# A change to a kernel

A Trainium2 kernel in raw Bass. Each change is traced through the code before it is run; then its result is given, and at the end why.

## The inputs

From the reference program:

~~~python
kernel_name = 'mk_early_fusion_d2_tok_img1024_r4_685913'
~~~

The reference program's inputs, by name, type and shape:

~~~text
x: float32 [16, 3, 96, 96]
txt: float32 [16, 128, 256]
L0_tok_cls_token: float32 [1, 1, 256]
L0_tok_cls_pos_embedding: float32 [1, 1, 256]
L0_tok_ln1_g: float32 [768]
L0_tok_ln1_b: float32 [768]
L0_tok_W: float32 [768, 256]
L0_tok_bias: float32 [256]
L0_tok_ln2_g: float32 [256]
L0_tok_ln2_b: float32 [256]
L0_attn_W_in: float32 [256, 560]
L0_attn_b_in: float32 [560]
L0_attn_A_log: float32 [16]
L0_attn_W_out: float32 [256, 256]
L0_attn_b_out: float32 [256]
L0_ffn_macro_w: float32 [256, 4]
L0_ffn_micro_w: float32 [4, 256, 2]
L0_ffn_gate_w: float32 [8, 256, 512]
L0_ffn_up_w: float32 [8, 256, 512]
L0_ffn_down_w: float32 [8, 512, 256]
L1_attn_Wq: float32 [256, 256]
L1_attn_bq: float32 [256]
L1_attn_Wk: float32 [256, 256]
L1_attn_bk: float32 [256]
L1_attn_Wv: float32 [256, 256]
L1_attn_bv: float32 [256]
L1_attn_Wf: float32 [256, 256]
L1_attn_bf: float32 [256]
L1_ffn_w1: float32 [4, 256, 1024]
L1_ffn_b1: float32 [4, 1024]
L1_ffn_w2: float32 [4, 1024, 256]
L1_ffn_b2: float32 [4, 256]
L1_ffn_wr: float32 [256, 4]
L1_ffn_br: float32 [4]
~~~

## The kernel

This version passes the check below. Parts that the changes do not touch are left out, as marked.

~~~python
from contextlib import ExitStack
import numpy as np
import concourse.bass as bass
from concourse import mybir
F32 = mybir.dt.float32
BF16 = mybir.dt.bfloat16
F16 = mybir.dt.float16
I32 = mybir.dt.int32
U32 = mybir.dt.uint32
ALU = mybir.AluOpType
ACT = mybir.ActivationFunctionType
AX = mybir.AxisListType.X
AXS = [mybir.AxisListType.X, mybir.AxisListType.XY]
P = 128
BATCH, TEXT, D = 16, 128, 256
GRID, PATCH, CH = 6, 16, 3
IMG = GRID * GRID + 1
SEQ = IMG + TEXT
PDIM = PATCH * PATCH * CH
PC = PDIM // P
KC = D // P
PER = 3
IT = -(-BATCH // PER)
IROWS = PER * IMG
IPAD = 112
LAST = BATCH - PER * (IT - 1)
NT = BATCH + IT
PB = IT * PER
NS = 16
SG = 3
SB = PB // SG
EPS = 1e-5
G0, E0, F0 = 4, 2, 512
SLOT0 = (BATCH * SEQ + G0 * (P - 1)) // P
W0N = 2 * KC * F0 + (F0 // P) * D
E1, F1, TOPK = 4, 1024, 2
SLOT1 = (TOPK * BATCH * SEQ + E1 * (P - 1)) // P
HF = F1 // F0
W1N = KC * F1 + (F1 // P) * D
W1W = E1 * W1N
PAY0 = D + E0
PAY1 = D + E1
TOKENS = NT * P
DUMP = 2 * TOKENS
RUNS = [(0, 6, P), (6, 6, P), (12, 4, P), (BATCH, IT - 1, IROWS), (NT - 1, 1, LAST * IMG)]
CW = 1024
NFULL = -(-BATCH * SEQ // P)
NCST = 3 * P + NT + 4 * NT + 4 * NFULL + SLOT1 + NT + TOPK * NT + 3
NCOL = 22
NWS = KC * (96 + D + D + 12)
XW0 = G0 * E0 * W0N
STOP = 5
# ... lines 53 to 59 stand in the diff
    return n + n % 2
class Region:
    def __init__(self, t, words, at=0):
        self.t, self.words, self.at = t, words, at
    def take(self, shape, dt=F32):
        n = int(np.prod(shape))
        words = n if dt not in (BF16, F16) else ceil_even(n) // 2
        assert self.at + words <= self.words, (self.at, words, self.words)
        ap = self.t[:, self.at:self.at + words]
        self.at += ceil_even(words)
        if dt != F32:
            ap = ap.bitcast(dt)
        if len(shape) == 1:
            return ap
        names = "abcdef"[:len(shape)]
        kw = {c: s for c, s in zip(names[1:], shape[1:])}
        return ap.rearrange(f"p ({' '.join(names)}) -> p {' '.join(names)}", **kw)
class Chain:
    def __init__(self, eng, sem):
        self.eng, self.sem, self.n, self.loop = eng, sem, 0, None
    def link(self, ins):
        ins.then_inc(self.sem, 1)
        if self.loop is None:
            self.n += 1
            self.eng.wait_ge(self.sem, self.n)
        else:
            self.loop[1] += 1
            self.eng.wait_ge(self.sem, self.loop[0] * self.loop[2] + (self.n + self.loop[1]))
    def begin(self, i, per):
        self.loop = [i, 0, per]
    def end(self, trips):
        assert self.loop[1] == self.loop[2], self.loop
        self.n += trips * self.loop[2]
        self.loop = None
C_BANKS = (7, 0)
Y_BANKS = (6, 7, 0)
def tile_rows(t):
    return P if t < BATCH else IROWS if t < NT - 1 else LAST * IMG
def token_tiles(eng, body, pair_of=None):
    with eng.Fori(0, BATCH // 2) as i:
        if pair_of is not None:
            pair_of[0] = i
        body(2 * i, P, 0)
        body(2 * i + 1, P, 1)
    with eng.Fori(0, (IT - 2) // 2) as j:
        body(BATCH + 2 * j, IROWS, 0)
        body(BATCH + 1 + 2 * j, IROWS, 1)
    body(NT - 2, IROWS, 0)
    body(NT - 1, LAST * IMG, 1)
def pipelined(eng, n, body):
    pairs = (n - 3) // 2
    body(0, 0, 0)
    body(1, 1, 0)
    with eng.Fori(1, 1 + pairs) as j:
        body(2 * j, 0, j)
        body(2 * j + 1, 1, j)
    for i in range(2 + 2 * pairs, n):
        body(i, i % 2, i // 2)
def known(i, value):
    return isinstance(i, int) and i == value
def batch_cols(view, t, rows):
    if rows == P:
        return view[:, :, bass.ds(t * SEQ + IMG, TEXT)]
    nb = rows // IMG
    part = view[:, :, bass.ds((t - BATCH) * (PER * SEQ), PER * SEQ)]
    return part.rearrange("p k (b s) -> p k b s", s=SEQ)[:, :, 0:nb, 0:IMG]
def wait_from(eng, sem, value):
    if isinstance(value, int) and value <= 0:
        return
    eng.wait_ge(sem, value)
def build(nc, txt, patches, wtok, cols, rows_a, consts, pe_table, wsmall, w0, wattn, rows_f, w1, wsmall1,
          b1rows, b2rows, out, stop=99):
    with ExitStack() as ctx:
        def sb(name, shape, dt=F32):
            return ctx.enter_context(nc.sbuf_tensor(name, shape, dt))
        def sem(name):
            return ctx.enter_context(nc.semaphore(name))
        h = sb("h", [P, NT, D])
        XW, YW = G0 * E0 * W0N, 16900
        X = sb("X", [P, XW])
        Y = sb("Y", [P, YW])
        stage = sb("stage", [P, 2, CW])
# ... lines 142 to 196 left out
        pt = ry.take([IT, PDIM])
# ... lines 198 to 203 left out
        rows = ry.take([6, D])
        r_g2, r_b2, r_tb, r_cls, r_cpos, r_bout = (rows[:, i, :] for i in range(6))
# ... lines 206 to 227 left out
        end = Region(X, XW, XW - (NSM1 + 2 * (F1 // P) * E1 + 2 * E1 * D))
# ... lines 229 to 236 left out
        XE = XW - (NSM1 + 2 * (F1 // P) * E1 + 2 * E1 * D)
        rx = Region(X, XE)
        wq, wk, wv, wf = (rx.take([KC, D]) for _ in range(4))
        tab = X[:, 4 * KC * D:NATT]
        k_cos, k_sin, k_nsin = (tab[:, i * SEQ:(i + 1) * SEQ] for i in range(3))
        k_maskA, k_maskB = tab[:, 3 * SEQ:3 * SEQ + P], tab[:, 3 * SEQ + P:4 * SEQ + P]
        rx.at = ceil_even(NATT)
        rowsF = rx.take([2, D])
        xnF = rx.take([2, D])
        xTi = rx.take([KC, PB * IMG])
        xTb = rx.take([2, KC, SEQ])
        qkT = rx.take([2, 2, KC, SEQ])
        qT, kT = qkT[:, :, 0], qkT[:, :, 1]
        tcos = rx.take([2, KC, SEQ])
        tsin = rx.take([2, KC, SEQ])
        vb = rx.take([2, 2, D])
        sA1, sB1 = rx.take([P]), rx.take([SEQ])
        pA, pB = rx.take([P]), rx.take([SEQ])
        pT1, pT2 = rx.take([SEQ]), rx.take([SEQ - P])
        oTb = rx.take([KC, P])
        oTi = rx.take([KC, PB * IMG])
        nmax, smax, psum_, rsum = (rx.take([2]) for _ in range(4))
        rg = Region(X, XE)
        b1b = rg.take([E1 * F1])
        early = Region(X, XE, rg.at)
        inrow1, intile1 = early.take([TOPK * NT, P], BF16), early.take([TOPK * NT, 3, SLOT1], BF16)
        back1 = rg.take([NT, D])
        mid1 = rg.take([2, F0])
        assert early.at <= rg.at
        pay1 = rg.take([NT, PAY1])
        back0 = pay1.rearrange("p t n -> p (t n)")[:, 0:NT * D].rearrange("p (t n) -> p t n", t=NT)
        wall1 = rg.take([SLOT1])
        x2G = rg.take([2, KC, P])
        x1in = rg.take([2, PAY1])
        y1buf = rg.take([2, D])
        x1h, x1l = rg.take([2, KC, P], F16), rg.take([2, KC, P], F16)
        hh1 = rg.take([2, F0])
        h1Th, h1Tl = rg.take([2, 4, P], F16), rg.take([2, 4, P], F16)
        csum = rg.take([D])
        w1h = Y[:, 0:W1W // 2].bitcast(F16)
        w1l = Y[:, W1W // 2:W1W].bitcast(F16)
        w0h = X[:, 0:XW // 2].bitcast(F16)
        w0l = X[:, XW // 2:XW].bitcast(F16)
        text_loaded = sem("text_loaded")
        patches_loaded = sem("patches_loaded")
        small_loaded = sem("small_loaded")
        consts_ready = sem("consts_ready")
        pads_zeroed = sem("pads_zeroed")
        dve_done = sem("dve_done")
        act_done = sem("act_done")
        var_ready = sem("var_ready")
        std_ready = sem("std_ready")
        nega_ready = sem("nega_ready")
        patch_normed = sem("patch_normed")
        patch_tr = sem("patch_tr")
        patch_copied = sem("patch_copied")
        tokb_psum = sem("tokb_psum")
        wt_scaled = sem("wt_scaled")
        tok_psum = sem("tok_psum")
        tok_added = sem("tok_added")
        tok_ready = sem("tok_ready")
        xn_ready = sem("xn_ready")
        xn_tr = sem("xn_tr")
        xT_copied = sem("xT_copied")
        bcd_psum = sem("bcd_psum")
        bc_copied = sem("bc_copied")
        dl_copied = sem("dl_copied")
        abs_ready = sem("abs_ready")
        sp_ready = sem("sp_ready")
        delta_ready = sem("delta_ready")
        decay_ready = sem("decay_ready")
        sc_ready = sem("sc_ready")
        y_psum = sem("y_psum")
        z_psum = sem("z_psum")
        g_ready = sem("g_ready")
        o_psum = sem("o_psum")
        h_added = sem("h_added")
        hb_added = sem("hb_added")
        stage_full = [sem("stage_full0"), sem("stage_full1")]
        stage_free = sem("stage_free")
        w_high = sem("w_high")
        x2_copied = sem("x2_copied")
        stats_ready = sem("stats_ready")
        route_psum = sem("route_psum")
        logits_ready = sem("logits_ready")
        sig_ready = sem("sig_ready")
        choice_ready = sem("choice_ready")
        count_psum = sem("count_psum")
        pay_ready = sem("pay_ready")
        x_in = [sem("x_in0"), sem("x_in1")]
        x_tr = sem("x_tr")
        x_w = sem("x_w")
        x_hi = sem("x_hi")
        x_lo = sem("x_lo")
        gate_psum = sem("gate_psum")
        up_psum = sem("up_psum")
        act_out = sem("act_out")
        h_ready = sem("h_ready")
        hT_psum = sem("hT_psum")
        hT_hi = sem("hT_hi")
        hT_lo = sem("hT_lo")
        y_done = sem("y_done")
        y_copied = sem("y_copied")
        y_out = [sem("y_out0"), sem("y_out1")]
        hot_ready = sem("hot_ready")
        map_psum = sem("map_psum")
        source_ready = sem("source_ready")
        dest_ready = sem("dest_ready")
        rows_stored = sem("rows_stored")
        taken_back = [sem(f"taken_back{i}") for i in range(len(RUNS))]
        added_back = sem("added_back")
        out_written = sem("out_written")
        slots_ready = sem("slots_ready")
        amax_ready = sem("amax_ready")
        amax_row = sem("amax_row")
        amax_all = sem("amax_all")
        amax_psum = sem("amax_psum")
        scale_ready = sem("scale_ready")
        attn_loaded = sem("attn_loaded")
        xTi_copied = sem("xTi_copied")
        xTb_copied = sem("xTb_copied")
        xTb_image = sem("xTb_image")
        q_psum = sem("q_psum")
        k_psum = sem("k_psum")
        v_psum = sem("v_psum")
        rope_mul = sem("rope_mul")
        rope_done = sem("rope_done")
        v_copied = sem("v_copied")
        s_psum = sem("s_psum")
        s_max = sem("s_max")
        p_exp = sem("p_exp")
        p_normed = sem("p_normed")
        pt_psum = sem("pt_psum")
        pt_copied = sem("pt_copied")
        ot_psum = sem("ot_psum")
        ot_copied = sem("ot_copied")
        pr_psum = sem("pr_psum")
        bf_added = sem("bf_added")
        h3_added = sem("h3_added")
        experts1_loaded = sem("experts1_loaded")
        small1_loaded = sem("small1_loaded")
        gb_ready = sem("gb_ready")
        gb_split = sem("gb_split")
        c_psum = sem("c_psum")
        biased = sem("biased")
        y_based = sem("y_based")
        NSMALL = 6
        class Layer0:
            scale, unscale = hscale[:, 0:1], hscale[:, 1:2]
            tiles, before, experts = SLOT0, 0, G0
            rows_in, rows_out = xs0, ys0
            wh, wl, per_expert = w0h, w0l, E0 * W0N
            x, y, xhi, xlo, mid, act_, hi, lo = xin, ybuf, xh, xl, sg, hh, hTh, hTl
            def w_in(e, k, up):
                return e * W0N + (up * KC + k) * F0
            def w_out(e, c):
                return e * W0N + 2 * KC * F0 + c * D
            ups, y_banks = 2, (6, 6)
        class Layer1:
            scale, unscale = hscale[:, 2:3], hscale[:, 3:4]
            tiles, before, experts = SLOT1, SLOT0, E1
            rows_in, rows_out = xs1, ys1
            wh, wl, per_expert = w1h, w1l, W1N
            x, y, xhi, xlo, mid, act_, hi, lo = x1in, y1buf, x1h, x1l, mid1, hh1, h1Th, h1Tl
# ... lines 401 to 406 left out
        def dump(sp):
# ... lines 408 to 413 left out
            if stop == 4:
                sp.wait_ge(h3_added, NT)
                sp.wait_ge(stage_free, AHEAD + XW // CW + W1W // CW)
            n = store_out(sp)
            sp.wait_ge(out_written, 16 * n)
        def store_out(sp, n=0):
            for k, (t, tiles, r) in enumerate(RUNS):
# ... lines 421 to 427 left out
                for b in range(PER * (t - BATCH), min(BATCH, PER * (t - BATCH + tiles))):
                    first = (b % PER) * IMG
                    sp.dma_start(out[b, 0:IMG, :], h[first:first + IMG, BATCH + b // PER, :]).then_inc(out_written, 16)
# ... lines 431 to 578 left out
        def ffn_pe(pe, L):
# ... lines 580 to 601 left out
            def product_out(i, s, base, slot):
# ... lines 603 to 605 left out
                for c in range(4):
                    off = base + L.w_out(s, c)
                    for n, (h_, w_) in enumerate(((L.hi, L.wh), (L.hi, L.wl), (L.lo, L.wh))):
# ... lines 609 to 638 left out
        def ffn_act(act, L):
# ... lines 640 to 650 left out
            def split_h(i, s):
                act.wait_ge(hT_psum, 2 * (L.before + i) + s + 1)
                nc.scalar.activation(L.hi[:, s, :, :].rearrange("p c r -> p (c r)"), PS[:, 4 + s, 0:F0], ACT.Copy,
# ... lines 654 to 716 left out
        def ffn_dve(dve, L):
# ... lines 718 to 739 left out
            def split_h(i, s):
                dve.wait_ge(hT_hi, 2 * (L.before + i) + s + 1)
                nc.vector.scalar_tensor_tensor(out=L.lo[:, s, :, :].rearrange("p c r -> p (c r)"), in0=PS[:, 4 + s, 0:F0],
                                               scalar=L.scale, in1=L.hi[:, s, :, :].rearrange("p c r -> p (c r)"),
# ... lines 744 to 799 left out
        def pe_rest(pe):
# ... lines 801 to 804 left out
            pe.wait_ge(stage_free, AHEAD + XW // CW)
# ... lines 806 to 818 left out
        def dve_rest(dve, chain, inverse_roots):
# ... lines 820 to 822 left out
            dve.wait_ge(stage_free, AHEAD + XW // CW)
            gate_up = w0h.rearrange("p (e n) -> p e n", e=G0 * E0)[:, :, 0:2 * KC * F0]
# ... lines 825 to 865 left out
        def sp_attention(sp):
# ... lines 867 to 871 left out
            first = XW // CW
            sp.wait_ge(added_back, len(RUNS))
            with sp.Fori(0, W1W // CW // 2) as n:
                for k in range(2):
                    sp.wait_ge(stage_free, first + 2 * n + (k + 1))
                    sp.dma_start(stage[:, k, :], w1[:, bass.ds((2 * n + k) * CW, CW)]).then_inc(stage_full[k], 16)
        def heads(eng, body):
            body(0, 0)
            body(1, 1)
            with eng.Fori(1, BATCH // 2 - 1) as j:
# ... lines 882 to 885 left out
        def pe_attention(pe):
            pe.wait_ge(attn_loaded, 32)
            for n in range(IT):
# ... lines 889 to 894 left out
            def text(b, slot):
                pe.wait_ge(xn_ready, NF + IT + b + 1)
                if known(b, 0):
                    pe.wait_ge(xTi_copied, IT)
# ... lines 899 to 948 left out
            project(0, 0)
            def batch(b, slot):
                scores(b, slot)
                if not known(b, BATCH - 1):
                    project(b + 1, 1 - slot)
                transpose_p(b, slot)
                if not known(b, 0):
                    out_text(b - 1, 1 - slot)
                if not (isinstance(b, int) and b >= BATCH - 2):
                    text(b + 2, slot)
                values(b, slot)
            heads(pe, batch)
            out_text(BATCH - 1, 1)
            for n in range(IT):
                r = tile_rows(BATCH + n)
                if n == 0:
                    pe.wait_ge(h3_added, BATCH)
                for m in range(KC):
                    ins = nc.tensor.matmul(PS[0:r, 6 - n, 0:D], oTi[:, m, n * IROWS:n * IROWS + r], wf[:, m, :],
                                           start=(m == 0), stop=(m == KC - 1))
                ins.then_inc(pr_psum, 1)
        def act_attention(act, roots):
            roots(5)
            for n in range(IT):
                act.wait_ge(xn_tr, AHEAD + NF + n + 1)
                nc.scalar.activation(xTi[:, :, n * IROWS:(n + 1) * IROWS],
                                     PS[:, 7, 0:KC * P].rearrange("p (k r) -> p k r", k=KC)[:, :, 0:IROWS],
                                     ACT.Copy).then_inc(xTi_copied, 1)
            def text(b, slot):
                act.wait_ge(xn_tr, AHEAD + NF + IT + b + 1)
                nc.scalar.activation(xTb[:, slot, :, IMG:SEQ], PS[:, 7, 0:KC * P].rearrange("p (k r) -> p k r", k=KC),
                                     ACT.Copy).then_inc(xTb_copied, 1)
            def exps(b):
                act.wait_ge(s_max, b + 1)
                nc.scalar.activation(pA, sA1, ACT.Exp, bias=nmax[:, 0:1], scale=SCALE, accum_out=psum_[:, 0:1])
                nc.scalar.activation(pB[0:SEQ - P, :], sB1[0:SEQ - P, :], ACT.Exp, bias=nmax[0:SEQ - P, 1:2], scale=SCALE,
                                     accum_out=psum_[0:SEQ - P, 1:2]).then_inc(p_exp, 1)
            def copy_pt(b):
                act.wait_ge(pt_psum, b + 1)
                nc.scalar.activation(pT1, PS[:, 4, 0:SEQ], ACT.Copy)
                nc.scalar.activation(pT2[0:SEQ - P, :], PS[0:SEQ - P, 4, SEQ:2 * SEQ - P], ACT.Copy).then_inc(pt_copied, 1)
            def copy_ot(b):
                act.wait_ge(ot_psum, b + 1)
                o_ = PS[:, 5, 0:KC * SEQ].rearrange("p (k r) -> p k r", k=KC)
                nc.scalar.activation(oTb, o_[:, :, IMG:SEQ], ACT.Copy).then_inc(ot_copied, 1)
                nc.scalar.activation(oTi[:, :, bass.ds(b * IMG, IMG)], o_[:, :, 0:IMG], ACT.Copy).then_inc(ot_copied, 1)
            def chunk(n, k, j):
                act.wait_ge(stage_full[k], 16 * (XW // CW // 2 + j + 1))
                nc.scalar.activation(w1h[:, bass.ds(n * CW, CW)], stage[:, k, :], ACT.Copy).then_inc(w_high, 1)
            act.wait_ge(small1_loaded, 32)
            nc.scalar.activation(gb1, c_b1c, ACT.Gelu).then_inc(gb_ready, 1)
            text(0, 0)
            text(1, 1)
            def run(b, slot, j):
                exps(b)
                copy_pt(b)
                if not (isinstance(b, int) and b >= BATCH - 2):
                    text(b + 2, slot)
                copy_ot(b)
                chunk(b, slot, j)
            run(0, 0, 0)
            run(1, 1, 0)
            with act.Fori(1, BATCH // 2 - 1) as j:
                run(2 * j, 0, j)
                run(2 * j + 1, 1, j)
            run(BATCH - 2, 0, BATCH // 2 - 1)
            run(BATCH - 1, 1, BATCH // 2 - 1)
        def pool_attention(pool):
            pool.wait_ge(attn_loaded, 32)
            pool.wait_ge(xTi_copied, IT)
            def image(b):
                pool.wait_ge(xn_tr, AHEAD + NF + IT + b + 1)
                nc.gpsimd.tensor_copy(xTb[:, b % 2, :, 0:IMG], xTi[:, :, b * IMG:(b + 1) * IMG]).then_inc(xTb_image, 1)
            def rope(b):
                pool.wait_ge(rope_mul, 2 * b + 2)
                nc.gpsimd.tensor_tensor(qkT[:, b % 2], tcos, tsin, ALU.add).then_inc(rope_done, 1)
            def bias(b):
                pool.wait_ge(xn_ready, NF + IT + b + 1)
                nc.gpsimd.tensor_tensor(h[:, b, :], h[:, b, :], rowsF[:, 1, :], ALU.add).then_inc(bf_added, 1)
            def low(n):
                k = n % 2
                pool.wait_ge(w_high, XW // CW + n + 1)
                nc.gpsimd.tensor_tensor(w1l[:, n * CW:(n + 1) * CW], stage[:, k, :], w1h[:, n * CW:(n + 1) * CW],
                                        ALU.subtract).then_inc(stage_free, 1)
            for n in range(IT):
                pool.wait_ge(xn_ready, NF + n + 1)
                nc.gpsimd.tensor_tensor(h[:, BATCH + n, :], h[:, BATCH + n, :], rowsF[:, 1, :], ALU.add)\
                    .then_inc(bf_added, 1)
            image(0)
            image(1)
            bias(0)
            bias(1)
            rope(0)
            for b in range(BATCH):
                if b < BATCH - 1:
                    rope(b + 1)
                if b < BATCH - 2:
                    image(b + 2)
                    bias(b + 2)
                low(b)
        def dve_attention(dve, chain, inverse_roots):
            moments_of_all(dve, chain, 2)
            inverse_roots()
            dve.wait_ge(y_done, SLOT0)
            def norm(n, t, slot):
                dve.wait_ge(xn_tr, NF + n + 1)
                nc.vector.tensor_scalar(xnF[:, slot:slot + 1, :], h[:, bass.ds(t, 1), :], mv[:, bass.ds(t, 1), 0],
                                        rstd[:, bass.ds(t, 1)], ALU.subtract, ALU.mult).then_inc(xn_ready, 1)
            for n in range(IT):
                norm(n, BATCH + n, n % 2)
            dve.wait_ge(attn_loaded, 32)
            def rope(b):
                for i, (bank, bias, done) in enumerate(((0, c_bq, q_psum), (1, c_bk, k_psum))):
                    dve.wait_ge(done, b + 1)
                    for m in range(KC):
                        nc.vector.scalar_tensor_tensor(out=tcos[:, i, m, :], in0=PS[:, bank, m * SEQ:(m + 1) * SEQ],
                                                       scalar=bias[:, m:m + 1], in1=k_cos, op0=ALU.add, op1=ALU.mult)
                        ins = nc.vector.scalar_tensor_tensor(
                            out=tsin[:, i, m, :], in0=PS[:, bank, (1 - m) * SEQ:(2 - m) * SEQ],
                            scalar=bias[:, 1 - m:2 - m], in1=k_sin if m else k_nsin, op0=ALU.add, op1=ALU.mult)
                    ins.then_inc(rope_mul, 1)
            def copy_v(b, slot):
                dve.wait_ge(v_psum, b + 1)
                nc.vector.tensor_tensor(vb[:, slot, 0, :], PS[:, 2, 0:D], rowsF[:, 0, :], ALU.add)
                nc.vector.tensor_tensor(vb[0:SEQ - P, slot, 1, :], PS[0:SEQ - P, 2, D:2 * D], rowsF[0:SEQ - P, 0, :],
                                        ALU.add).then_inc(v_copied, 1)
            def maxima(b):
                dve.wait_ge(s_psum, b + 1)
                nc.vector.tensor_tensor(sA1, PS[:, 3, 0:P], k_maskA, ALU.add)
                chain.link(nc.vector.tensor_tensor_reduce(sB1[0:SEQ - P, :], PS[0:SEQ - P, 3, P:P + SEQ],
                                                          k_maskB[0:SEQ - P, :], 1.0, -3e38, ALU.add, ALU.max,
                                                          smax[0:SEQ - P, 1:2]))
                chain.link(nc.vector.tensor_reduce(smax[:, 0:1], sA1, AX, ALU.max))
                nc.vector.tensor_scalar(nmax, smax, -SCALE, None, ALU.mult).then_inc(s_max, 1)
            def normalise_p(b):
                dve.wait_ge(p_exp, b + 1)
                chain.link(nc.vector.reciprocal(rsum, psum_))
                nc.vector.tensor_scalar(pA, pA, rsum[:, 0:1], None, ALU.mult)
                nc.vector.tensor_scalar(pB[0:SEQ - P, :], pB[0:SEQ - P, :], rsum[0:SEQ - P, 1:2], None, ALU.mult)\
                    .then_inc(p_normed, 1)
            def add_text(b):
                dve.wait_ge(bf_added, IT + b + 1)
                dve.wait_ge(pr_psum, b + 1)
                hb = h[:, bass.ds(b, 1), :]
                nc.vector.tensor_tensor(hb, PS[:, 6, 0:D].unsqueeze(1), hb, ALU.add).then_inc(h3_added, 1)
                dve.wait_ge(h3_added, b + 1)
                nc.vector.bn_stats(stats[:, bass.ds(b, 1), 0, :], hb).then_inc(stats_ready, 1)
            chain.link(nc.vector.memset(smax[:, :], 0.0))
            chain.link(nc.vector.memset(psum_[:, :], 1.0))
            dve.wait_ge(gb_ready, 1)
            chain.link(nc.vector.tensor_copy(gbh, gb1))
            nc.vector.tensor_tensor(gbl, gb1, gbh, ALU.subtract).then_inc(gb_split, 1)
            norm(IT, 0, 0)
            norm(IT + 1, 1, 1)
            rope(0)
            copy_v(0, 0)
            def batch(b, slot):
                maxima(b)
                if not (isinstance(b, int) and b >= BATCH - 2):
                    norm(b + (IT + 2), b + 2, slot)
                normalise_p(b)
                if not known(b, BATCH - 1):
                    rope(b + 1)
# ... lines 1112 to 1117 left out
            with dve.Fori(1, BATCH // 2 - 1) as j:
# ... lines 1119 to 1125 left out
            for n in range(IT):
                r = tile_rows(BATCH + n)
# ... lines 1128 to 1148 left out
        def pe_experts1(pe):
            pe.wait_ge(small1_loaded, 32)
            pe.wait_ge(stage_free, AHEAD + XW // CW + W1W // CW)
# ... lines 1152 to 1162 left out
            pe_route(pe, (3, 1), x2G, pay1, wr1, 4, 1)
            pe_scale(pe, 1)
            pe_count(pe, 1)
            pe_slots(pe, 1, TOPK * NT, SLOT1, inrow1, intile1)
            pe.wait_ge(slots_ready, 2)
            pe.wait_ge(dest_ready, 2)
            ffn_pe(pe, Layer1)
        def pool_experts1(pool):
            ffn_pool(pool, Layer1)
        def dve_experts1(dve, chain, inverse_roots):
            moments_of_all(dve, chain, 3)
            inverse_roots()
            dve_norm(dve, pay1)
            def add_bias(a_):
                chain.link(nc.vector.tensor_reduce(amax[:, 3:4], c_b1c, AX, ALU.max, apply_absolute_value=True))
                chain.link(nc.vector.scalar_tensor_tensor(out=a_, in0=a_, scalar=float(D), in1=amax[:, 3:4],
                                                          op0=ALU.mult, op1=ALU.add))
            dve.wait_ge(stage_free, AHEAD + XW // CW + W1W // CW)
            dve_bound(dve, chain, w1h.rearrange("p (e n) -> p e n", e=E1)[:, :, 0:KC * F1], add_bias)
            dve_scale(dve, chain, 1)
            dve.wait_ge(c_psum, 1)
            for i, bank in enumerate(C_BANKS):
                ins = nc.vector.tensor_tensor(rest1[:, 2 * i:2 * i + 2, :], PS[:, bank, :].rearrange("p (e n) -> p e n", e=2),
                                              b2all[:, 2 * i:2 * i + 2, :], ALU.add)
            chain.link(ins)
            chain.link(nc.vector.tensor_tensor(csum, rest1[:, 0, :], rest1[:, 1, :], ALU.add))
            for e in (2, 3):
                chain.link(nc.vector.tensor_tensor(csum, csum, rest1[:, e, :], ALU.add))
            chain.link(nc.vector.tensor_tensor(rest1, b2all, rest1, ALU.subtract))
            chain.link(nc.vector.tensor_tensor(rest1, rest1, csum.unsqueeze(1).broadcast_to([P, E1, D]), ALU.add))
            dve.wait_ge(route_psum, 2 * NT)
            lg, l2 = ra[:, 0:4, :], ra[:, 4:8, :]
            nc.vector.tensor_tensor(lg, PS[:, 6, 0:4 * NT].rearrange("p (t g) -> p g t", g=4),
                                    c_br.unsqueeze(2).broadcast_to([P, 4, NT]), ALU.add).then_inc(logits_ready, 1)
            dve.wait_ge(logits_ready, 2)
            v1, v2 = ra[:, 8, :], ra[:, 9, :]
            first_max(chain, lg, v1, oh[:, 0])
            chain.link(nc.vector.scalar_tensor_tensor(out=l2, in0=oh[:, 0], scalar=-1e30, in1=lg, op0=ALU.mult, op1=ALU.add))
            first_max(chain, l2, v2, oh[:, 1])
            nc.vector.tensor_tensor(rb[:, 1, :], v2, v1, ALU.subtract).then_inc(logits_ready, 1)
            dve.wait_ge(sig_ready, 2)
            ga, gb_ = gates[:, 0, :], gates[:, 1, :]
            chain.link(nc.vector.tensor_scalar(ra[:, 10, :], rb[:, 0, :], 1.0, None, ALU.add))
            chain.link(nc.vector.reciprocal(ga, ra[:, 10, :]))
            chain.link(nc.vector.tensor_tensor(gb_, ga, rb[:, 0, :], ALU.mult))
            chain.link(nc.vector.tensor_tensor(rb[:, 4:8, :], oh[:, 0], over(ga, 4), ALU.mult))
            chain.link(nc.vector.tensor_tensor(rb[:, 8:12, :], oh[:, 1], over(gb_, 4), ALU.mult))
            chain.link(nc.vector.tensor_tensor(rb[:, 4:8, :], rb[:, 4:8, :], rb[:, 8:12, :], ALU.add))
            chain.link(nc.vector.tensor_copy(pay1[:, :, D:PAY1], rb[:, 4:8, :].rearrange("p g t -> p t g")))
            dve.sem_inc(pay_ready, 1)
            positions(dve, chain, TOPK, SLOT1, 1, inrow1, intile1)
            ffn_dve(dve, Layer1)
            for k, (t, n, r) in enumerate(RUNS):
                dve.wait_ge(taken_back[k], 16 * 3)
                for c, part in enumerate((back0, back1)):
                    nc.vector.tensor_tensor(h[0:r, t:t + n, :], h[0:r, t:t + n, :], part[0:r, t:t + n, :], ALU.add)\
                        .then_inc(added_back, 1)
                    dve.wait_ge(added_back, len(RUNS) + 2 * k + c + 1)
        @block.sync
        def _(sp):
            sp.dma_start(pt[0:IPAD, :, :], patches.rearrange("j r f -> r j f")).then_inc(patches_loaded, 16)
            sp.dma_start(wt, wtok).then_inc(small_loaded, 16)
            sp.dma_start(ccols[:, 0:20], cols).then_inc(small_loaded, 16)
            sp.dma_start(rows.rearrange("p a n -> p (a n)"), rows_a.broadcast_to([P, 6 * D])).then_inc(small_loaded, 16)
            sp.dma_start(cst[:, :], consts).then_inc(small_loaded, 16)
            sp.dma_start(petab[0:IPAD, :], pe_table).then_inc(small_loaded, 16)
            sp.dma_start(wsm[:, :], wsmall).then_inc(small_loaded, 16)
            sp.dma_start(h[:, 0:BATCH, :], txt.rearrange("b s d -> s b d")).then_inc(text_loaded, 16)
            with sp.Fori(0, XW // CW // 2) as n:
                for k in range(2):
                    sp.wait_ge(stage_free, 2 * n + (k + 1))
                    sp.dma_start(stage[:, k, :], w0[:, bass.ds((2 * n + k) * CW, CW)]).then_inc(stage_full[k], 16)
            if stop <= 2:
                dump(sp)
                return
            sp_rest(sp)
            dump(sp)
# ... lines 1240 to 1245 stand in the diff
        @block.gpsimd
        def _(pool):
            nc.gpsimd.memset(onesb[:, :], 1.0).then_inc(consts_ready, 1)
            nc.gpsimd.memset(onesf[:, :], 1.0).then_inc(consts_ready, 1)
            nc.gpsimd.memset(xT[:, :, BATCH * SEQ:], 0.0).then_inc(pads_zeroed, 1)
            pool.wait_ge(pads_zeroed, 1)
            nc.gpsimd.memset(h[96:P, BATCH:NT, :], 0.0).then_inc(pads_zeroed, 1)
            pool.wait_ge(pads_zeroed, 2)
            pool.sem_inc(stage_free, 2)
            split_chunks(pool, w0h, w0l, XW, 0)
            if stop > 2:
                pool_rest(pool)
        @block.scalar
        def _(act):
            chain = Chain(act, act_done)
            pair_of = [0]
            def roots(n):
                act.wait_ge(var_ready, n)
                nc.scalar.activation(std, var, ACT.Sqrt).then_inc(std_ready, 1)
            def high_half(high, n, k, j):
                act.wait_ge(stage_full[k], 16 * (j + 1))
                nc.scalar.activation(high[:, bass.ds(n * CW, CW)], stage[:, k, :], ACT.Copy).then_inc(w_high, 1)
            act.wait_ge(small_loaded, 16 * NSMALL)
            chain.link(nc.scalar.activation(c_nega, c_alog, ACT.Exp))
            nc.scalar.mul(c_nega, c_nega, -1.0).then_inc(nega_ready, 1)
            roots(1)
            for j in range(IT):
                for half in range(2):
                    act.wait_ge(patch_tr, 2 * j + half + 1)
                    if j >= 2:
                        act.wait_ge(tok_psum, j - 1)
                    bank = PS[:, 1 + 2 * (j % 2) + half, 0:3 * IPAD].rearrange("p (c r) -> p c r", c=3)
                    nc.scalar.activation(pT[:, j % 2, 3 * half:3 * half + 3, :], bank, ACT.Copy)\
                        .then_inc(patch_copied, 1)
                high_half(w0h, j, j % 2, j // 2)
            roots(2)
            act.sem_inc(xT_copied, AHEAD)
            roots(3)
            def copy_xT(t, rows, slot):
                act.wait_ge(xn_tr, t + 1 + AHEAD)
                src = PS[:, slot, 0:KC * P].rearrange("p (k r) -> p k r", k=KC)[:, :, 0:rows]
                if rows != P:
                    src = src.rearrange("p k (b s) -> p k b s", s=IMG)
                nc.scalar.activation(batch_cols(xT, t, rows), src, ACT.Copy).then_inc(xT_copied, 1)
            act.wait_ge(pads_zeroed, 2)
            token_tiles(act, copy_xT)
            for n in range(9):
                g, c = n // 3, (n % 3) * 2 * SEQ
                act.wait_ge(bcd_psum, n + 1)
                nc.scalar.activation(sD[32 * g:32 * g + 32, c:c + 2 * SEQ], PS[64:96, n % 2 + 2, 0:2 * SEQ],
                                     ACT.Identity, bias=c_bcd[64:96, :]).then_inc(dl_copied, 1)
            act.wait_ge(dl_copied, 9)
            chain.link(nc.scalar.activation(sA[0:96, :], sD[0:96, :], ACT.Abs))
            chain.link(nc.scalar.activation(sA[0:96, :], sA[0:96, :], ACT.Exp, scale=-1.0))
            nc.scalar.activation(sA[0:96, :], sA[0:96, :], ACT.Ln, bias=1.0).then_inc(sp_ready, 1)
            act.wait_ge(delta_ready, 1)
            nc.scalar.activation(sA[0:96, :], sD[0:96, :], ACT.Exp, scale=c_nega).then_inc(decay_ready, 1)
            def gelu_z(t, rows, slot):
                for m in range(KC):
                    act.wait_ge(z_psum, t + 1)
# ... lines 1306 to 1316 stand in the diff
        @block.tensor
        def _(pe):
            pe.wait_ge(small_loaded, 16 * NSMALL)
            for c in range(PC):
                ins = nc.tensor.matmul(PS[:, 0, 0:D], c_b1[:, c:c + 1].broadcast_to([P, P]), wt[:, c, :],
                                       start=(c == 0), stop=(c == PC - 1))
            ins.then_inc(tokb_psum, 1)
            def tok_matmul(j):
                pe.wait_ge(patch_copied, 2 * j + 2)
                if j == 0:
                    pe.wait_ge(wt_scaled, 1)
                if j >= 2:
                    pe.wait_ge(tok_added, j - 1)
                for c in range(PC):
                    ins = nc.tensor.matmul(PS[0:IPAD, 5 + j % 2, 0:D], pT[:, j % 2, c, :], wt[:, c, :],
                                           start=(c == 0), stop=(c == PC - 1))
                ins.then_inc(tok_psum, 1)
            for j in range(IT):
                pe.wait_ge(patch_normed, j + 1)
                if j >= 2:
                    pe.wait_ge(patch_copied, 2 * j - 2)
                for half in range(2):
                    for c in range(3):
                        ins = nc.tensor.transpose(PS[:, 1 + 2 * (j % 2) + half, c * IPAD:(c + 1) * IPAD],
                                                  pt[0:IPAD, j, (3 * half + c) * P:(3 * half + c + 1) * P],
                                                  k_ident[0:IPAD, 0:IPAD])
                    ins.then_inc(patch_tr, 1)
                if j >= 1:
                    tok_matmul(j - 1)
            tok_matmul(IT - 1)
            pe.sem_inc(xn_tr, AHEAD)
            def tr(t, rows, slot):
                pe.wait_ge(xn_ready, t + 1)
                pe.wait_ge(xT_copied, t + 1)
                for k in range(KC):
                    ins = nc.tensor.transpose(PS[:, slot, k * P:(k + 1) * P], xn[:, slot, k * P:(k + 1) * P], k_ident)
                ins.then_inc(xn_tr, 1)
            token_tiles(pe, tr)
            for n in range(PB // 2):
                if n == 0:
                    pe.wait_ge(xT_copied, NT + AHEAD)
                if n >= 2:
                    pe.wait_ge(bc_copied, n - 1)
                    pe.wait_ge(dl_copied, n - 1)
                for k in range(KC):
                    ins = nc.tensor.matmul(PS[0:96, 2 + n % 2, 0:2 * SEQ], wbcd[:, k, :],
                                           xT[:, k, 2 * n * SEQ:2 * (n + 1) * SEQ], start=(k == 0), stop=(k == KC - 1))
                ins.then_inc(bcd_psum, 1)
            def scan_sum():
                pe.wait_ge(sc_ready, 2)
                for t in range(NT):
                    b0 = t if t < BATCH else (t - BATCH) * PER
                    g, b = b0 // SB, b0 % SB
                    nb = min(PER, BATCH - b0)
                    rows_ = P if t < BATCH else nb * IMG
                    c = SB * IMG + b * TEXT if t < BATCH else b * IMG
                    part = sA[32 * g:32 * g + 32, c:c + rows_]
                    ins = nc.tensor.matmul(PS[0:rows_, Y_BANKS[g], t:t + 1], part, onesf[32 * g:32 * g + 32, 0:1],
                                           start=True, stop=True)
                ins.then_inc(y_psum, 1)
            def z_matmul(t, rows, slot):
                for m in range(KC):
                    out_ = PS[:, 2 + slot, m * P:m * P + rows]
                    if rows != P:
                        out_ = out_.rearrange("p (b s) -> p b s", s=IMG)
                    for k in range(KC):
                        rhs = batch_cols(xT, t, rows)[:, k]
                        ins = nc.tensor.matmul(out_, wz[:, k, m * P:(m + 1) * P], rhs, start=(k == 0),
                                               stop=(k == KC - 1))
                ins.then_inc(z_psum, 1)
            def o_matmul(t, rows, slot):
                pe.wait_ge(g_ready, t + 1)
                pe.wait_ge(h_added, t + 1)
                for k in range(KC):
                    ins = nc.tensor.matmul(PS[0:rows, 4 + slot, 0:D], gT[:, slot, k, 0:rows], wout[:, k, :],
                                           start=(k == 0), stop=(k == KC - 1))
                ins.then_inc(o_psum, 1)
# ... lines 1394 to 1399 left out
            with pe.Fori(1, BATCH // 2) as i:
# ... lines 1401 to 1404 left out
            for t in range(BATCH, NT):
                z_matmul(t, tile_rows(t), t % 2)
                o_matmul(t - 1, tile_rows(t - 1), (t - 1) % 2)
            o_matmul(NT - 1, tile_rows(NT - 1), (NT - 1) % 2)
# ... lines 1409 to 1412 left out
        def _(dve):
# ... lines 1414 to 1429 left out
            for j in range(IT):
# ... lines 1431 to 1433 left out
            for j in range(IT):
# ... lines 1435 to 1437 left out
            for j in range(IT):
# ... lines 1439 to 1454 left out
            for j in range(IT):
# ... lines 1456 to 1459 left out
            dve.wait_ge(tok_added, IT)
            for j in range(IT):
                ins = nc.vector.bn_stats(stats[0:IPAD, BATCH + j, 0, :], h[0:IPAD, BATCH + j, :])
            chain.link(ins)
            for j in range(IT):
# ... lines 1465 to 1468 left out
            for j in range(IT):
# ... lines 1470 to 1473 left out
            chain.link(nc.vector.tensor_tensor(image, image, r_g2[0:IPAD, :].unsqueeze(1).broadcast_to([IPAD, IT, D]),
                                               ALU.mult))
            nc.vector.tensor_tensor(image, image, petab[0:IPAD, :].unsqueeze(1).broadcast_to([IPAD, IT, D]),
# ... lines 1477 to 1485 left out
            def norm(t, rows, slot):
# ... lines 1487 to 1489 left out
            token_tiles(dve, norm)
# ... lines 1491 to 1504 left out
            for lo, hi, at_ in ((0, IMG, 0), (IMG, SEQ, SB * IMG)):
                state, cc = (v[0:96, :].rearrange("p (b s) -> p b s", s=SEQ)[:, :, lo:hi] for v in (sS, sC))
                nc.vector.tensor_tensor(sA[0:96, at_:at_ + SB * (hi - lo)].rearrange("p (b s) -> p b s", b=SB),
# ... lines 1508 to 1516 left out
            def add_scan(t, rows, slot):
                ht = h[0:rows, bass.ds(t, 1), :]
                dve.wait_ge(o_psum, t + 1)
                nc.vector.scalar_tensor_tensor(out=ht, in0=PS[0:rows, 4 + slot, 0:D].unsqueeze(1),
                                               scalar=yv[0:rows, bass.ds(t, 1)], in1=ht, op0=ALU.mult, op1=ALU.add)\
                    .then_inc(h_added, 1)
                dve.wait_ge(h_added, t + 1 + AHEAD)
                nc.vector.tensor_tensor(ht, ht, r_bout[0:rows, :].unsqueeze(1), ALU.add).then_inc(hb_added, 1)
                dve.wait_ge(hb_added, t + 1)
                nc.vector.bn_stats(stats[:, bass.ds(t, 1), 0, :], h[:, bass.ds(t, 1), :]).then_inc(stats_ready, 1)
            token_tiles(dve, add_scan)
# ... lines 1528 to 1571 left out
def lay_out(i):
# ... lines 1573 to 1576 left out
    patches = np.zeros((IT, IPAD, PDIM), np.float32)
    patches[:, :IROWS] = pt.reshape(IT, IROWS, PDIM)
# ... lines 1579 to 1630 left out
~~~

## The check

Each version is built for the chip and then run in the instruction-level simulator with its race detector on. The run must end, and the outputs must be finite and agree with the reference within bounds. A version can fail by a data race, a semaphore race, a deadlock, NaN or inf, wrong values, a read of memory that it has not written, or a refusal by the build. The simulator fills memory that was never written with NaN and refuses most reads of bytes that still belong to an earlier tile. The race detector takes semaphore waits and drains, with what follows from them, as order. Queue order serves between TensorE's matmuls and transposes, except in the row-tile case below; on another engine it does not order a compute instruction's write after an earlier compute instruction's read, whatever the distance. It also counts as data races, when nothing orders them, two engines on one PSUM bank and 32-partition quadrant, reads included; two matmuls from different row tiles of one tiling mode into one bank and quadrant; and two Pool instructions in which different Q7 cores both read or both write the same 16 partitions, the cores being counted from each operand's start partition. A wait on an engine's compute instruction covers its earlier compute instructions. Most reads of SBUF or PSUM bytes last written under another tensor's name are refused, padding included.

## Change 1, to the kernel above

~~~diff
--- before.py
+++ after.py
@@ -53,7 +53,8 @@
 SCALE = float(D) ** -0.5
 NATT = 4 * KC * D + 3 * SEQ + P + SEQ
 NSM1 = 4 * KC + (F1 // P) * E1 + E1
-EARLY = XW0 // CW - BATCH
+ALONE = 12
+LATE = XW0 // CW - IT - ALONE
 AHEAD = 2
 SAT = 17.0
 def ceil_even(n):
@@ -1240,6 +1241,9 @@
         def split_chunks(pool, hi, lo, words, first):
             for n in range(first, first + words // CW):
                 cols_ = slice((n - first) * CW, (n - first + 1) * CW)
+                if IT <= n < IT + ALONE:
+                    pool.wait_ge(stage_full[n % 2], 16 * (n // 2 + 1))
+                    nc.gpsimd.tensor_copy(hi[:, cols_], stage[:, n % 2, :]).then_inc(w_high, 1)
                 pool.wait_ge(w_high, n + 1)
                 nc.gpsimd.tensor_tensor(lo[:, cols_], stage[:, n % 2, :], hi[:, cols_], ALU.subtract)\
                     .then_inc(stage_free, 1)
@@ -1306,11 +1310,16 @@
                     ins = nc.scalar.activation(gT[:, slot, m, 0:rows], PS[:, 2 + slot, m * P:m * P + rows], ACT.Gelu,
                                                bias=c_bz[:, m:m + 1])
                 ins.then_inc(g_ready, 1)
-                if rows == P:
-                    high_half(w0h, t + EARLY, slot, pair_of[0] + EARLY // 2)
-            for n in range(IT, EARLY):
-                high_half(w0h, n, n % 2, n // 2)
-            token_tiles(act, gelu_z, pair_of)
+            first = IT + ALONE
+            with act.Fori(0, LATE // 2) as i:
+                for k in range(2):
+                    gelu_z(2 * i + k, P, k)
+                    high_half(w0h, 2 * i + (k + first), k, i + first // 2)
+            with act.Fori(LATE // 2, BATCH // 2) as i:
+                for k in range(2):
+                    gelu_z(2 * i + k, P, k)
+            for t in range(BATCH, NT):
+                gelu_z(t, tile_rows(t), t % 2)
             if stop <= 2:
                 return
             act_rest(act, roots)
~~~

### Trace

**Step 1. The diff, hunk by hunk.**
- Hunk 1: `EARLY` goes; `ALONE = 12` and `LATE = XW0 // CW - IT - ALONE` come in.
- Hunk 2: `split_chunks` on Pool gains, for `IT <= n < IT + ALONE`, a wait on `stage_full[n % 2]` and a `tensor_copy` from `stage` into `hi` that increments `w_high`.
- Hunk 3: on ScalarE, `high_half` leaves `gelu_z`. The loop over 6 and 7 and the `token_tiles` call go. A `Fori(0, LATE // 2)` does two gelus and two chunks per trip, a `Fori(LATE // 2, BATCH // 2)` does gelus only, and a Python loop does the image tiles.

**Step 2. The constants.** IT = ceil(16/3) = 6 and NT = 22. W0N = 2·2·512 + 4·256 = 3072, so XW0 = 8·3072 = 24576, which is 24 chunks of 1024. Before, EARLY = 8: ScalarE made chunks 0 to 5 in the patch loop, then 6 and 7, then 8 to 23. Now LATE = 24 − 6 − 12 = 6. ScalarE makes 0 to 5, Pool 6 to 17, ScalarE 18 to 23. The total is 24, each chunk once. `EARLY` has no use left in the printed lines.

**Step 3. Indices of the ScalarE loops.** With `first` = 18, trip i = 0 gives chunks 18 and 19 in slots 0 and 1. Trip 1 gives 20 and 21, and trip 2 gives 22 and 23. The value waited for is 16·(i + 9 + 1): chunk 18 is the tenth load of slot 0, so 160 is right; at i = 2 it is 192, the twelfth load. The gelus run t = 0 to 5, then 6 to 15, then 16 to 21, with slot t % 2 throughout, the same as `token_tiles` gave. `gelu_z` waits for `z_psum` at t + 1, which holds for a loop expression and for an integer. `pair_of` stays unused and harmless.

**Step 4. Is the new Pool operand legal?** `tensor_copy` reads fp32 `stage` and writes F16 `hi`, both in SBUF and over all 128 partitions. GpSimd can do this; no PSUM is touched. The bytes of `stage` for chunk 6 come from the load counted by `stage_full[0]` ≥ 16·4 = 64, the fourth load of slot 0. Chunk 17 waits for `stage_full[1]` ≥ 16·9 = 144, the ninth load of slot 1. Both counts fit.

**Step 5. Can SP overwrite `stage` under the new copy?** SP loads chunk m after `stage_free` ≥ m + 1. Pool starts it at 2 and adds one after each subtraction, so chunk m needs the subtraction of chunk m − 2. That subtraction follows the copy on the Pool queue, and a wait on an engine's compute instruction covers its earlier compute instructions. The slot is safe.

**Step 6. Does Pool see its own copy before it subtracts?** The Trainium skill's GPSIMD page says that consecutive Pool instructions are no barrier between cores, but here each core reads only its own partitions. The code also puts `pool.wait_ge(w_high, n + 1)` between them. Whether that wait means the copy depends on who can increment `w_high`.

**Step 7. The first handover, ScalarE to Pool.** The subtraction of chunk 5 waits for `w_high` ≥ 6. Only ScalarE's chunks 0 to 5 have counted by then, so all six are in. Pool's copy of 6 makes 7. Could ScalarE add something here? Its next increment is chunk 18, gated by `stage_full[0]` ≥ 160, far from chunk 6. At n = 6 the wait for 7 can be met by Pool's copy alone. A middle chunk, n = 12, waits for 13 after its own copy, with ScalarE still shut out: chunk 18 cannot be loaded until much later.

**Step 8. The second handover, Pool to ScalarE.** When can chunk 18 be loaded? SP at n = 9, k = 0 waits for `stage_free` ≥ 2·9 + 1 = 19. That is 2 plus 17 subtractions, chunks 0 to 16. Chunk 17's copy and subtraction are not in that count. So after the subtraction of 16, with `w_high` = 17, two things run free of each other:
- Pool: waits for `stage_full[1]` ≥ 144, copies 17, increments `w_high`, then waits for `w_high` ≥ 18.
- SP loads 18, `stage_full[0]` reaches 160, and ScalarE runs `high_half` for 18 and increments `w_high`.

Either increment lifts the count from 17 to 18. Pool's wait at n = 17 can therefore be met by ScalarE's chunk 18 while Pool's own copy of 17 is unfinished.

**Step 9. Does anything else order ScalarE's increment after Pool's copy?** Before it, ScalarE runs `gelu_z(0)` and `gelu_z(1)`, which wait for `z_psum`. The printed route to these goes through `xT`, the norms and the TensorE matmuls. From Pool it takes `pads_zeroed`, set before `split_chunks`, and, through the loads of ScalarE's chunks 0 to 5, the subtractions of chunks 0 to 3. Lines 1394 to 1399 are left out; no printed line makes TensorE or VectorE depend on chunk 17 there, as the printed waits on `stage_free` ≥ 26 stand in `pe_rest` and `dve_rest`. Nor is ScalarE's increment ordered after Pool's wait. In time Pool may well be far ahead, but that is timing and not order.

**Step 10. Later chunks.** Chunk 19 needs `stage_free` ≥ 20, which includes the subtraction of 17. From there each `w_high` value has ScalarE as its only source, and the subtraction of 18 waits for 19, which needs both increments. The ambiguity is confined to the value 18.

**Step 11. Deadlock?** ScalarE gives chunks 0 to 5 without Pool beyond `stage_free`. Pool's 6 to 17 need only SP. ScalarE's 18 to 23 come between gelus that do not wait for weights. In the last loops nothing waits for a chunk. No cycle appears.

**Step 12. Memory reached earlier.** Chunks 8 to 17 now land in X at words 4096 to 9215 for the high half, and at 12288 words further for the low half, before the gelus. Whether an early buffer stands in X is in lines left out; `pt` and `rows` are taken from `ry`. No finding is based on this. Attention's `w_high` waits start at 25, after all 24, so those counts still agree.

**Step 13. Forecast.** Data, counts and values are otherwise sound, and the numbers would come out right if Pool stays ahead. The fault met first is at the second handover: `w_high` ≥ 18 can be met by Pool's copy of 17 or by ScalarE's copy of 18, unordered. A detector that goes by semaphore order should report a semaphore race. The remaining doubt is whether it reports on this schedule, where Pool probably passes that wait long before ScalarE arrives.

Verdict before the run: it fails with a semaphore race (chance of passing: 23 in 100).

### Result

The version failed with a semaphore race.

~~~text
SemaphoreRace: Activation (I-1262) increments semaphore 138:w_high from 18 to 19 and is not ordered after Pool (I-236)'s wait for it >= 18, which can be met by Pool (I-234) (incremented it to 18) and also by this update: on hardware the wait may pass after either.
~~~

## Trying a fix

Step 8 found this fault: Activation I-1262 is the `high_half` of chunk 18, Pool I-234 the copy of chunk 17, and Pool I-236's wait is that copy's `w_high` ≥ 18. A repair can order ScalarE's first late increment after that wait; `stage_free` ≥ 20, which counts subtraction 17, does so.

~~~diff
--- before.py
+++ after.py
@@ -1312,4 +1312,5 @@
                 ins.then_inc(g_ready, 1)
             first = IT + ALONE
+            act.wait_ge(stage_free, AHEAD + first)
             with act.Fori(0, LATE // 2) as i:
                 for k in range(2):
~~~

`stage_free` starts at 2, so 20 means that Pool has passed its wait for 18 and finished subtraction 17. All later `w_high` increments follow on ScalarE. Pool's chunks 6 to 17 need only SP, so the new wait closes no cycle, and only Pool increments `stage_free`. The doubt left is a fault hidden so far, such as an early buffer in X under chunks 6 to 17; the late stage at which the first fault appeared speaks against it. Chance of passing: 88 in 100.

The patched version passed the check.

The pass confirms that ordering `w_high`'s late increments behind `stage_free` ≥ 20 ends the race, though the patched version was not run on a chip. Chunks 6 to 17 stay on Pool, so the fault is cured without taking the change back. That only Pool increments `stage_free` was read from the printed lines; for the lines left out, the try rests on the pass. The order is more than needed: standing before the `Fori`, the wait also holds `gelu_z(0)`, which needs no chunk. Placed just before the first late `high_half`, it would leave `gelu_z(0)` free of Pool; that placement was not run.

## Why change 1 failed

Before the change ScalarE alone incremented `w_high`, so program order put each count after the one before it. With a second writer, an increment that a wait does not count, but that could satisfy it in place of one that it counts, is safe only when it is ordered after that wait, or after the increments that the wait does count. At the second handover it was ordered after neither.

Harm on a chip is unclear. An early pass would drop the completion wait between Pool's copy and its subtraction. The Trainium skill's GPSIMD page demands that wait when a different core wrote the partitions, but here each core reads its own, and the page has a core start the next instruction after its share of the last. Whether that share's writes would have landed by then is open, and it was not run.

The trace in hindsight. The forecast was right, and step 8 decided it. Step 9 is false in "Before it, ScalarE runs `gelu_z(0)` and `gelu_z(1)`": in the first trip `high_half` for chunk 18 follows `gelu_z(0)` alone, and `gelu_z(1)` comes after it. The conclusion stands, and the result settles step 9's reliance on left-out lines: nothing there orders the pair. Step 13's doubt is settled too: the checker reports even when Pool's increment came first. Step 12 left the early buffers in X open; the patched version makes the same early writes, and its pass covers them in the simulator.

To carry over. When work counted by one semaphore is moved to a second engine, check at each handover whether the next increment of the engine that takes over is ordered after every wait that it could satisfy in place of the other engine's increments, or after the increments which that wait counts. Here the buffer-free count shows how far the engines may overlap.
